# A change to a kernel

A Trainium2 kernel in raw Bass. Each change is traced through the code before it is run; then its result is given, and at the end why.

## The inputs

From the reference program:

~~~python
kernel_name = 'mk_seq_preln_d2_jaxref_r8_099da6'
~~~

The reference program's inputs, by name, type and shape:

~~~text
L0_attn_u: float32 [1, 2048, 128]
L0_attn_W_in: float32 [1064, 128]
L0_attn_conv_w: float32 [288, 1, 4]
L0_attn_conv_b: float32 [288]
L0_attn_dt_bias: float32 [8]
L0_attn_A_log: float32 [8]
L0_attn_D_param: float32 [8]
L0_attn_ln_gamma: float32 [256]
L0_attn_ln_beta: float32 [256]
L0_attn_W_gate: float32 [256, 256]
L0_attn_b_gate: float32 [256]
L0_attn_W_out: float32 [128, 512]
L0_ffn_ln1_w: float32 [128]
L0_ffn_ln1_b: float32 [128]
L0_ffn_ln2_w: float32 [128]
L0_ffn_ln2_b: float32 [128]
L0_ffn_Wqkv: float32 [128, 384]
L0_ffn_bqkv: float32 [384]
L0_ffn_Wo: float32 [128, 128]
L0_ffn_bo: float32 [128]
L0_ffn_gate_W: float32 [128, 8]
L0_ffn_fc1_w: float32 [8, 512, 128]
L0_ffn_fc1_b: float32 [8, 512]
L0_ffn_fc2_w: float32 [8, 128, 512]
L0_ffn_fc2_b: float32 [8, 128]
L1_attn_in_proj_w: float32 [128, 512]
L1_attn_in_proj_b: float32 [512]
L1_attn_conv_w: float32 [256, 1, 4]
L1_attn_conv_b: float32 [256]
L1_attn_x_proj_w: float32 [256, 288]
L1_attn_x_proj_b: float32 [288]
L1_attn_dt_proj_w: float32 [16, 256]
L1_attn_dt_proj_b: float32 [256]
L1_attn_D: float32 [256]
L1_attn_out_proj_w: float32 [256, 128]
L1_attn_out_proj_b: float32 [128]
L1_ffn_w1_w: float32 [512, 128]
L1_ffn_w1_s: float32 [512]
L1_ffn_w2_w: float32 [512, 128]
L1_ffn_w2_s: float32 [512]
L1_ffn_h1_w: float32 [512, 512]
L1_ffn_h1_s: float32 [512]
L1_ffn_h2_w: float32 [512, 512]
L1_ffn_h2_s: float32 [512]
L1_ffn_w3_w: float32 [128, 512]
L1_ffn_w3_s: float32 [128]
~~~

## The kernel

This version passes the check below. Parts that the changes do not touch are left out, as marked.

~~~python
from contextlib import ExitStack
import concourse.bass as bass
from concourse import mybir
F32 = mybir.dt.float32
F32R = mybir.dt.float32r
BF16 = mybir.dt.bfloat16
ALU = mybir.AluOpType
ACT = mybir.ActivationFunctionType
AX = mybir.AxisListType
P = 128
T = 2048
D = 128
BLK = 512
NB = T // BLK
TPB = BLK // P
# ... lines 16 to 22 left out
FC = FF // P
# ... lines 24 to 32 left out
XA, XB, BREP, CREP, DTREP, Z0A, Z0B, X0A, X0B = range(9)
PJ_ORDER = (BREP, CREP, DTREP, Z0A, Z0B, X0A, X0B, XA, XB)
PJ_ACT = (BREP, CREP, DTREP, Z0A, Z0B)
_COLS = [
    ("conv0_w", 4 * CONV), ("conv0_b", 4), ("dt_bias", 1), ("a_log", 1), ("d0", 2), ("gamma", 2), ("beta", 2),
    ("b_gate", 2), ("ln1_w", 1), ("ln1_b", 1), ("ln2_w", 1), ("ln2_b", 1), ("bq", 1), ("bk", 1),
# ... lines 39 to 42 left out
COL = {}
_n = 0
for _name, _w in _COLS:
    COL[_name] = _n
    _n += _w
NCOL = _n
class Order:
    def __init__(self, eng, sem):
        self.eng, self.sem, self.n = eng, sem, 0
    def did(self, ins):
        ins.then_inc(self.sem, 1)
        self.n += 1
        return self.n
    def wait(self, n=None):
        self.eng.wait_ge(self.sem, self.n if n is None else n)
# ... lines 58 to 61 left out
    def bank(self, *name):
        return self.banks[self.at[name] % len(self.banks)]
# ... lines 64 to 68 left out
def build(nc, a):
# ... lines 70 to 76 left out
    def sb(name, shape, dt, at=None):
        size = 4 if dt in (F32, F32R) else 2
        for s in shape[1:]:
            size *= s
        size = (size + 31) // 32 * 32
        if at is None:
            at = free[0]
            free[0] += size
        t = nc.alloc_sbuf_tensor_at(name, shape, dt, offset=at + BASE)
        t_end[name] = at + size
        return t
    t_end = {}
    BASE = (nc.sbuf_base + 31) // 32 * 32
    with ctx:
        x_tok = sb("x_tok", [P, NT, D], F32)
        cols = sb("cols", [P, NCOL], F32)
        ident = sb("ident", [P, P], F32)
        identb = sb("identb", [P, P], BF16)
        maskneg = sb("maskneg", [P, P], BF16)
        headmask = sb("headmask", [P, H0, HD0], F32)
# ... lines 97 to 102 stand in the diff
        ln_rs = sb("ln_rs", [P, 2, TPB], F32)
        xn = sb("xn", [P, TPB, D], F32)
        xT = [sb("xT_hi", [D, BLK], F32R), sb("xT_lo", [D, BLK], F32R)]
        SHARED = free[0]
        inner = sb("inner", [P, NT, D], F32)
        I_END = free[0]
        VW = HA * (HDA + 1)
        KZ_BYTES, QA_BYTES, V_BYTES = HA * BLK * 2, HA // 2 * BLK * 2, (NT * VW + 32) * 4
        KZ = [[I_END + (NB * half + b) * KZ_BYTES // 2 for b in range(NB)] for half in range(2)]
        QA = [I_END + NB * KZ_BYTES + b * QA_BYTES for b in range(NB)]
        V_AT = QA[0] + NB * QA_BYTES
        P_AT = V_AT + V_BYTES
        free[0] = KZ[0][0]
        cacc = sb("cacc", [P, 2, BLK], F32)
        wk = sb("wk", [P, CONV, DI], F32)
        assert free[0] <= KZ[0][1]
# ... lines 119 to 125 left out
        free[0] = KZ[1][0]
        convin = sb("convin", [P, 2, CONV - 1 + BLK], F32)
        free[0] = max(free[0], KZ[1][1])
        dt, cs, ecs, bdec = ([sb(f"{n}_even", [P, BLK], F32)] for n in ("dt", "cs", "ecs", "bdec"))
        free[0] = max(free[0], KZ[1][2])
        cs_bc = sb("cs_bc", [P, CS_SLOTS, H0, P], F32)
        xdt = sb("xdt", [P, 2, H0, HD0], F32)
        stmp = sb("stmp", [P, DI], F32)
        dt_tok = sb("dt_tok", [P, 2, H0], F32)
        ncs_tok = sb("ncs_tok", [P, 2, H0], F32)
        yst = sb("yst", [P, TPB, 6], F32)
        ymv = sb("ymv", [P, TPB, 2], F32)
        assert free[0] <= QA[0]
        free[0] = QA[0]
        w_raw = sb("w_raw", [P, 9 * P], F32)
        x0T = sb("x0T", [D, CONV - 1 + BLK], F32)
# ... lines 142 to 155 stand in the diff
        yn = sb("yn", [P, TPB, DI], F32)
        yg = sb("yg", [P, 2, BLK], F32)
        sg = sb("sg", [P, 2, BLK], F32)
        y2 = sb("y2", [P, 2, BLK], F32)
        tap_bc = sb("tap_bc", [P, CONV, DI], F32, at=t_end["y2"] - 4096)
        P_END = P_AT + 2 * 4 * 2 * BLK * 4
        assert free[0] <= P_END
        free[0] = P_END
        qk_parts = sb("qk_parts", [P, 2, 3, BLK], BF16)
        blank = sb("blank", [P, 2, BLK], BF16)
        free[0] = max(free[0], A_NEED)
        A_END = free[0]
        wqkv_raw = sb("wqkv_raw", [P, 3, P], F32)
        nx = sb("nx", [P, BLK], F32)
        pl_st = sb("pl_st", [P, TPB, 6], F32)
        pl_mv = sb("pl_mv", [P, TPB, 2], F32)
        pl_ve = sb("pl_ve", [P, 2, TPB], F32)
# ... lines 173 to 273 left out
        bank = [psum[:, i, :] for i in range(8)]
        s_pair = [psum[:, 0:2, :], psum[:, 2:4, :]]
        S = {n: sem(n) for n in """
            ln_var ln_rstd ln_turned ln_xn pj_act pj_dve xT_lo yn_done yg_done sg_done end_act x_mixed xT_hi
            pj_filled dec_done tok_dve turned m_done xs_ready e_done e_causal y_done state_done
            s_filled yt_filled yb_filled gate_filled out_filled conv_hist dt_done
            dt_lnd cs_done eb_done conv_done y2_done y_var y_rstd cs_saved nx_ready parts_rest
# ... lines 281 to 289 left out
            in_win in_taps wk_ready in_wg in_wo stored pool_order consts act_order a_ready dve_order consts_r
            """.split()}
        def C(name, j=0, w=1):
            return cols[:, COL[name] + j:COL[name] + j + w]
        def ln_stats_dve(o, dve, u, src, double=False, wait=True):
            for i in range(TPB):
                o.did(dve.bn_stats(ln_st[:, i, :], src[:, i, :]))
            o.wait()
            for i in range(TPB):
                o.did(dve.bn_aggr(ln_mv[:, i, :], ln_st[:, i, :]))
            o.wait()
            if double:
                o.did(dve.tensor_scalar(ln_ve[:, 1, :], ln_mv[:, :, 1], 1.0 + EPS, EPS * EPS, ALU.mult, ALU.add))
            dve.tensor_scalar(ln_ve[:, 0, :], ln_mv[:, :, 1], EPS, None, ALU.add).then_inc(S["ln_var"], 1)
            if wait:
                dve.wait_ge(S["ln_rstd"], u + 1)
        def ln_apply_dve(dve, u, src, dst, which):
            if u >= 1:
                dve.wait_ge(S["ln_turned"], u)
            for i in range(TPB):
                ins = dve.tensor_scalar(dst[:, i, :], src[:, i, :], ln_mv[:, i, 0:1], ln_rs[:, which, i:i + 1],
                                        ALU.subtract, ALU.mult)
# ... lines 312 to 337 left out
        def mixer_fills(what, b, n):
            return {("front", 0): [("x", b, 0)], ("front", 1): [("pj", b, j) for j in PJ_ORDER[0:2]],
                    ("front", 2): [("pj", b, j) for j in PJ_ORDER[2:7]], ("front", 3): [("pj", b, j) for j in PJ_ORDER[7:9]],
                    ("end", 0): [("yt", b, 0), ("yt", b, 1)], ("end", 1): [("yb", b, 0), ("yb", b, 1)],
                    ("end", 3): [("gate", b, 0), ("gate", b, 1)], ("end", 4): [("out", b, 0)],
                    ("end", 5): [("mix", b, 0)], ("prep", 1): [("px", b, 0)],
                    ("prep", 2): [("pq", b, 0), ("pk", b, 0), ("pv", b, 0)]}.get((what, n), [])
        def mixer_emptied(kind, b, j):
            if kind == "pj":
                return (S["pj_act"], 5 * b + PJ_ACT.index(j) + 1) if j in PJ_ACT else (S["xs_ready"], 4 * b + j + 3) if j <= XB \
                    else (S["pj_dve"], 2 * b + j - 6)
            return {"x": (S["xT_hi"], b + 1), "yt": (S["yn_done"], 2 * b + j + 1), "yb": (S["yg_done"], 2 * b + j + 1),
                    "gate": (S["sg_done"], 2 * b + j + 1), "out": (S["end_act"], b + 1),
                    "mix": (S["x_mixed"], b + 1), "px": (S["nx_ready"], b + 1), "pq": (S["qk_evac"], 2 * b + 1),
                    "pk": (S["qk_evac"], 2 * b + 2), "pv": (S["v_done"], b + 1)}[kind]
        ring = Fillings(bank[0:3] + bank[5:7], [name for n in range(5) for name in mixer_fills("front", 0, n)] +
                        [name for g in range(G_END) for part in mixer_parts(g) for name in mixer_fills(*part)], mixer_emptied)
        def front_pe(pe, b, part):
            if part == 0:
                ln_pe(pe, b, ring.take(pe, "x", b, 0))
            if part in (1, 2):
# ... lines 359 to 361 left out
                for j in PJ_ORDER[0:2] if part == 1 else PJ_ORDER[2:7]:
                    out = ring.take(pe, "pj", b, j)
                    pe.matmul(out[:, :], w_raw[:, j * P:(j + 1) * P], x0T[:, CONV - 1:], start=True, stop=True).then_inc(S["pj_filled"], 1)
            if part == 3:
                if b == 0:
                    pe.wait_ge(S["wk_ready"], CONV)
                for j in PJ_ORDER[7:9]:
                    out = ring.take(pe, "pj", b, j)
# ... lines 370 to 374 left out
        def chunk_front_pe(pe, g):
# ... lines 376 to 382 left out
            pe.transpose(turn_a[:, 2 * P:3 * P], bdec[b % 2][:, cc], ident[:, :]).then_inc(S["turned"], 1)
# ... lines 384 to 388 left out
            pe.matmul(turn_b[:, 2 * P:3 * P], xs[b % 2][0:NS0, 2, cc], xs[b % 2][0:NS0, 3, cc], start=True, stop=True).then_inc(S["turned"], 1)
# ... lines 390 to 406 left out
        def end_pe(pe, b, part):
            if part == 0:
                pe.wait_ge(S["y_done"], TPB * (b + 1))
                for pair in range(2):
                    out = ring.take(pe, "yt", b, pair)
# ... lines 412 to 416 left out
            elif part == 1:
                pe.wait_ge(S["yn_done"], 2 * b + 2)
                for half in range(2):
                    out = ring.take(pe, "yb", b, half)
# ... lines 421 to 423 left out
            elif part == 3:
                pe.wait_ge(S["yg_done"], 2 * b + 2)
                if b == 0:
                    pe.wait_ge(S["in_wg"], 16)
                for m in range(2):
                    out = ring.take(pe, "gate", b, m)
                    for k in range(2):
                        ins = pe.matmul(out[:, :], wg_raw[:, 2 * k + m, :], yg[:, k, :], start=(k == 0), stop=(k == 1))
                    ins.then_inc(S["gate_filled"], 1)
            elif part == 4:
                pe.wait_ge(S["pj_dve"], 2 * b + 2)
                pe.wait_ge(S["y2_done"], b + 1)
                out = ring.take(pe, "out", b, 0)
                for k in range(4):
                    src = skip[:, b % 3, k, :] if k < 2 else y2[:, k - 2, :]
                    ins = pe.matmul(out[:, :], wg_raw[:, 4 + k, :], src, start=(k == 0), stop=(k == 3))
                ins.then_inc(S["out_filled"], 1)
            elif part == 5:
                out = ring.take(pe, "mix", b, 0)
                pe.wait_ge(S["end_act"], b + 1)
                for i in range(TPB):
                    ins = pe.transpose(out[:, i * P:(i + 1) * P], dte[:, i * P:(i + 1) * P], ident[:, :])
                ins.then_inc(S["out_filled"], 1)
        def front_act(o, act, b, part):
            def pj(j):
                act.wait_ge(S["pj_filled"], 9 * b + PJ_ORDER.index(j) + 1)
                return ring.bank("pj", b, j)[:, :]
            if part == 0:
                act.wait_ge(S["ln_turned"], b + 1)
                if b == 0:
                    act.wait_ge(S["consts"], 1)
                    act.activation(x0T[:, 0:CONV - 1], one[:, 0:1].broadcast_to([P, CONV - 1]), ACT.Copy, scale=0.0)
                else:
                    act.wait_ge(S["pj_filled"], 9 * b)
                    act.wait_ge(S["xT_hi"], b)
                    o.did(act.activation(x0T[:, 0:CONV - 1], x0T[:, BLK:], ACT.Copy))
                    o.wait()
                act.activation(x0T[:, CONV - 1:], ring.bank("x", b, 0)[:, :], ACT.Copy).then_inc(S["xT_hi"], 1)
            elif part == 1:
                act.wait_ge(S["conv_hist"], b + 1)
# ... lines 464 to 484 stand in the diff
                act.wait_ge(S["cs_done"], b + 1)
                if b >= 1:
                    act.wait_ge(S["dec_done"], b)
                act.activation(ecs[b % 2][:, :], cs[b % 2][:, :], ACT.Exp)
                for c in range(TPB):
                    cc = slice(c * P, (c + 1) * P)
                    ins = act.activation(eb[:, cc], cs[b % 2][:, cc], ACT.Exp, scale=-1.0, bias=cs[b % 2][:, (c + 1) * P - 1:(c + 1) * P])
                ins.then_inc(S["eb_done"], 1)
                for n, j in enumerate((BREP, CREP)):
                    act.wait_ge(S["conv_done"], 2 * b + n + 1)
                    act.activation(xs[b % 2][:, j, :], cacc[:, n, :], ACT.Silu, bias=C("conv0_b", j)).then_inc(S["xs_ready"], 1)
                for j in (XA, XB):
                    act.activation(xs[b % 2][:, j, :], pj(j), ACT.Silu, bias=C("conv0_b", j)).then_inc(S["xs_ready"], 1)
        cs_rows = nc.dram_tensor("cs_rows", (NB, H0, BLK), F32, kind="Internal").ap()
        cs_in = [sem(f"cs_in{n}") for n in range(CS_SLOTS)]
# ... lines 500 to 514 left out
        def chunk_act(act, g):
# ... lines 516 to 520 left out
            for h in range(H0):
                ins = act.activation(edec[:, s, h, :], cs_bc[:, g % CS_SLOTS, h, :], ACT.Exp, bias=ncs_tok[:, s, h:h + 1])
                if h % 4 == 3:
                    ins.then_inc(S["e_done"], 1)
        def chunk_pool(pool, g):
            for half in range(2):
                pool.wait_ge(S["e_done"], 2 * g + half + 1)
                tile = edec[:, g % 2, 4 * half:4 * half + 4, :]
                pool.affine_select(out=tile, in_=tile, compare_op=ALU.is_ge, fill=0.0, base=0,
                                   pattern=[[0, 4], [1, P]], channel_multiplier=-1).then_inc(S["e_causal"], 1)
        def end_act(act, b, part):
            if part == 1:
                if b >= 1:
                    act.wait_ge(S["y2_done"], b)
                for half in range(2):
                    act.wait_ge(S["yb_filled"], 2 * b + half + 1)
# ... lines 537 to 548 stand in the diff
            return dve.tensor_tensor(out, value, hi.bitcast(F32), ALU.subtract)
        conv0_at = {}
        def conv0_dve(o, dve, b, taps):
            for k in taps:
                for j in range(2):
                    w = C("conv0_w", CONV * (BREP + j) + k)
                    if k == 0:
                        dve.wait_ge(S["pj_act"], 5 * b + j + 1)
                        conv0_at[j] = o.did(dve.tensor_scalar(cacc[:, j, :], convin[:, j, 0:BLK], w, None, ALU.mult))
                        continue
                    o.wait(conv0_at[j])
                    ins = dve.scalar_tensor_tensor(cacc[:, j, :], convin[:, j, k:k + BLK], w, cacc[:, j, :], ALU.mult, ALU.add)
                    if k < CONV - 1:
                        conv0_at[j] = o.did(ins)
                    else:
                        ins.then_inc(S["conv_done"], 1)
        def front_early_dve(o, dve, b, part):
            if part == 0:
                src = x_tok[:, b * TPB:(b + 1) * TPB, :]
                ln_stats_dve(o, dve, b, src)
                ln_apply_dve(dve, b, src, xn, 0)
            elif part == 2:
                dve.wait_ge(S["conv_hist"], b + 1)
                if b >= 1:
# ... lines 573 to 581 stand in the diff
                    dve.wait_ge(S["cs_saved"], 16 * (b - 1))
                for c in range(TPB):
                    cc = slice(c * P, (c + 1) * P)
                    ins = dve.tensor_tensor_scan(cs[b % 2][:, cc], one[:, 0:1].broadcast_to([P, P]), dtA[:, cc], 0.0,
                                                 ALU.mult, ALU.add)
                ins.then_inc(S["cs_done"], 1)
                conv0_dve(o, dve, b, (2, 3))
        def front_late_dve(o, dve, b, part):
            if part == 0:
                if b == 0:
                    dve.memset(convin[:, :, 0:CONV - 1], 0.0).then_inc(S["conv_hist"], 1)
                else:
                    dve.tensor_copy(convin[:, :, 0:CONV - 1], convin[:, :, BLK:BLK + CONV - 1]).then_inc(S["conv_hist"], 1)
            elif part == 2:
                if b >= 3:
                    dve.wait_ge(S["out_filled"], 2 * (b - 3) + 1)
                for n in range(2):
                    dve.wait_ge(S["pj_filled"], 9 * b + PJ_ORDER.index(X0A) + n + 1)
                    dve.wait_ge(S["pj_act"], 5 * b + 4 + n)
                    dve.tensor_tensor(skip[:, b % 3, n, :], ring.bank("pj", b, X0A + n)[:, :], sz[:, n, :], ALU.mult).then_inc(S["pj_dve"], 1)
        def front_pool(o, pool, b, part):
            if part == 0:
                ln_pool(pool, b)
            elif part == 3:
                if b >= 2:
                    pool.wait_ge(S["state_done"], TPB * (b - 1) + 1)
                pool.wait_ge(S["xs_ready"], 4 * b + 2)
                pool.wait_ge(S["eb_done"], b + 1)
                o.did(pool.tensor_tensor(bdec[b % 2][:, :], xs[b % 2][:, 2, :], eb[:, :], ALU.mult))
                pool.tensor_tensor(cdec[b % 2][:, :], xs[b % 2][:, 3, :], ecs[b % 2][:, :], ALU.mult).then_inc(S["dec_done"], 1)
        def end_pool(o, pool, b, part):
            if part == 1:
                pool.wait_ge(S["y_var"], b + 1)
                pool.tensor_tensor(ln_rs[:, 0, :], ln_ve[:, 0, :], mhalf[:, 0:TPB], ALU.pow).then_inc(S["y_rstd"], 1)
            elif part == 3:
# ... lines 617 to 623 stand in the diff
            if g >= 2:
                dve.wait_ge(S["s_filled"], g - 1)
            dve.tensor_copy(dt_tok[:, s, :], turn_a[:, 0:P:NS0]).then_inc(S["tok_dve"], 1)
            dve.tensor_scalar(ncs_tok[:, s, :], turn_a[:, P:2 * P:NS0], -1.0, None, ALU.mult).then_inc(S["tok_dve"], 1)
            dve.tensor_copy(bd_tok[:, s, :], turn_a[:, 2 * P:3 * P]).then_inc(S["tok_dve"], 1)
            dve.wait_ge(S["turned"], 2 * g + 2)
            dve.wait_ge(S["tok_dve"], 4 * g + 1)
            dve.tensor_tensor(xdt[:, s, :, :], turn_b[:, 0:2 * P].rearrange("p (h d) -> p h d", h=H0),
                              dt_tok[:, s, :].unsqueeze(2).broadcast_to([P, H0, HD0]), ALU.mult).then_inc(S["tok_dve"], 1)
        def chunk_mid_dve(dve, g):
            s = g % 2
            for half in range(2):
                hs = slice(4 * half, 4 * half + 4)
                dve.wait_ge(S["e_causal"], 2 * g + half + 1)
                dve.tensor_tensor(mdec[:, s, hs, :], edec[:, s, hs, :],
                                  turn_b[:, 2 * P:3 * P].unsqueeze(1).broadcast_to([P, 4, P]), ALU.mult).then_inc(S["m_done"], 1)
        def chunk_back_dve(o, dve, g):
# ... lines 641 to 645 left out
            for half in range(2):
                ins = dve.scalar_tensor_tensor(y_fm[b % 2][:, half, cc], xs[b % 2][:, half, cc], C("d0", half),
                                               ys_bank[:, half * P:(half + 1) * P], ALU.mult, ALU.add)
            dve.tensor_tensor(stmp[:, :], ys_bank[:, 2 * P:4 * P], headmask[:, :, :].rearrange("p h d -> p (h d)"),
                              ALU.mult).then_inc(S["y_done"], 1)
            dve.wait_ge(S["y_done"], g + 1)
            dve.scalar_tensor_tensor(state[:, (g + 1) % 2, :], state[:, g % 2, :], ecs[b % 2][:, (c + 1) * P - 1:(c + 1) * P],
                                     stmp[:, :], ALU.mult, ALU.add).then_inc(S["state_done"], 1)
        def end_early_dve(o, dve, b, part):
            if part != 1:
                return
            for i in range(TPB):
                dve.wait_ge(S["yt_filled"], 2 * b + i // 2 + 1)
                src = ring.bank("yt", b, i // 2)[:, (i % 2) * DI:(i % 2 + 1) * DI]
                o.did(dve.bn_stats(yst[:, i, :], src))
            o.wait()
            for i in range(TPB):
                o.did(dve.bn_aggr(ymv[:, i, :], yst[:, i, :]))
            o.wait()
            dve.tensor_scalar(ln_ve[:, 0, :], ymv[:, :, 1], EPS, None, ALU.add).then_inc(S["y_var"], 1)
            dve.wait_ge(S["y_rstd"], b + 1)
            if b >= 1:
                dve.wait_ge(S["yb_filled"], 2 * b)
            for i in range(TPB):
                src = ring.bank("yt", b, i // 2)[:, (i % 2) * DI:(i % 2 + 1) * DI]
                ins = dve.tensor_scalar(yn[:, i, :], src, ymv[:, i, 0:1], ln_rs[:, 0, i:i + 1], ALU.subtract, ALU.mult)
                if i % 2:
                    ins.then_inc(S["yn_done"], 1)
        def end_late_dve(o, dve, b, part):
            if part == 5:
                dve.wait_ge(S["out_filled"], 2 * b + 2)
                xb = x_tok[:, b * TPB:(b + 1) * TPB, :]
                dve.tensor_tensor(xb, ring.bank("mix", b, 0)[:, :].rearrange("p (i d) -> p i d", i=TPB), xb,
                                  ALU.add).then_inc(S["x_mixed"], 1)
        SCALE = HDA ** -0.5
        part_dram = nc.dram_tensor("qk_part_rows", (2, 3, P, T), BF16, kind="Internal").ap()
        Q_ROWS, K_ROWS = (0, 0, 1, 1, 0, 2), (0, 1, 0, 1, 2, 0)
        M_ROW = len(Q_ROWS) * HDA
        m_loaded = [sem(f"m_loaded{n}") for n in range(4)]
        ITEMS = [(b, grp) for b in range(NB) for grp in range(4)]
        def units(k):
            b, grp = ITEMS[k]
            return [(b, 4 * grp + hh, i, c) for hh in range(4) for i in range(TPB) for c in range(b + 1)]
        unit_base = [0]
        for k in range(16):
            unit_base.append(unit_base[-1] + len(units(k)))
        def unit_share(k, step):
# ... lines 693 to 698 left out
        def prep_bank(kind, b):
            return fill_bank(kind, b) if b == NB - 1 else ring.bank(kind, b, 0)
        def prep_take(pe, kind, b):
            return take(pe, kind, b) if b == NB - 1 else ring.take(pe, kind, b, 0)
# ... lines 703 to 717 left out
        def prep_act(act, b, n):
            if n == 1:
# ... lines 720 to 722 left out
                act.activation(nx[:, :], prep_bank("px", b)[:, :], ACT.Identity, scale=C("ln1_w"), bias=C("ln1_b")).then_inc(S["nx_ready"], 1)
            elif n == 2:
                for j, (kind, bias) in enumerate((("pq", "bq"), ("pk", "bk"))):
# ... lines 726 to 729 left out
                    act.activation(qk_parts[:, j, 0, :], prep_bank(kind, b)[:, :], ACT.Identity, bias=C(bias))
                    act.activation(qk_f[:, j, :], prep_bank(kind, b)[:, :], ACT.Identity, bias=C(bias)).then_inc(S["qk_evac"], 1)
            elif n == 3:
                for j in range(2):
                    act.wait_ge(S["parts_rest"], 2 * b + j + 1)
                    act.activation(qk_parts[:, j, 1, :], qk_r[:, j, :], ACT.Copy).then_inc(S["parts_mid"], 1)
        def prep_pool(o, pool, b, n):
# ... lines 737 to 740 left out
            elif n == 1:
# ... lines 742 to 745 left out
                pool.tensor_tensor(ib, ib, bo[:, :].unsqueeze(1).broadcast_to([P, TPB, D]), ALU.add).then_inc(S["bo_added"], 1)
# ... lines 747 to 756 left out
        def prep_dve(o, dve, b, n):
            u = NB + b
            src = x_tok[:, b * TPB:(b + 1) * TPB, :]
            if n == 0:
# ... lines 761 to 763 left out
                o.wait()
                for i in range(TPB):
                    o.did(dve.bn_aggr(pl_mv[:, i, :], pl_st[:, i, :]))
                o.wait()
                o.did(dve.tensor_scalar(pl_ve[:, 1, :], pl_mv[:, :, 1], 1.0 + EPS, EPS * EPS, ALU.mult, ALU.add))
                dve.tensor_scalar(pl_ve[:, 0, :], pl_mv[:, :, 1], EPS, None, ALU.add).then_inc(S["ln_var"], 1)
            elif n == 1:
                dve.wait_ge(S["ln_rstd"], u + 1)
                dve.wait_ge(S["ln_turned"], u)
                for i in range(TPB):
                    ins = dve.tensor_scalar(xn[:, i, :], src[:, i, :], pl_mv[:, i, 0:1], pl_rs[:, 1, i:i + 1],
                                            ALU.subtract, ALU.mult)
                ins.then_inc(S["ln_xn"], 1)
                for i in range(TPB):
                    ins = dve.tensor_scalar(inner[:, b * TPB + i, :], src[:, i, :], pl_mv[:, i, 0:1], pl_rs[:, 0, i:i + 1],
                                            ALU.subtract, ALU.mult)
                ins.then_inc(S["inner_ready"], 1)
            elif n == 2:
# ... lines 782 to 786 left out
                dve.tensor_tensor(v_out, prep_bank("pv", b)[:, :].rearrange("p (i h e) -> p i h e", i=TPB, e=HDA),
                                  bv[:, :].rearrange("p (h e) -> p h e", e=HDA).unsqueeze(1).broadcast_to([P, TPB, HA, HDA]),
                                  ALU.add).then_inc(S["v_done"], 1)
# ... lines 790 to 821 left out
        def prep_sp(sp):
# ... lines 823 to 827 left out
            sp.wait_ge(S["pj_act"], 5 * NB)
# ... lines 829 to 837 left out
            sp.wait_ge(S["dt_done"], NB)
# ... lines 839 to 967 left out
        def mneg_dve(o, dve, k):
# ... lines 969 to 974 left out
            dve.tensor_scalar(mneg[:, k % 2, :], mneg[:, k % 2, :], -1.0, None, ALU.mult).then_inc(S["mneg_done"], 1)
# ... lines 976 to 1019 left out
        def probs_act(act, k, kp, hh):
# ... lines 1021 to 1027 left out
            act.activation(probs[:, st % 2, hh, :, lo:], s_pair[n % 2][:, :, lo:], ACT.Exp, scale=SCALE).then_inc(S["p_done"], 1)
# ... lines 1029 to 1093 left out
        def o_copy_act(act, k):
# ... lines 1095 to 1097 left out
            act.activation(o_sb[:, :], bank[7][:, :], ACT.Copy).then_inc(S["o_copied"], 1)
# ... lines 1099 to 1117 left out
        def tail_tok_dve(dve, k):
# ... lines 1119 to 1128 left out
            dve.tensor_tensor(dst, tok[:, :, :, 0:HDA], rden[:, k % 2, :, :, :].broadcast_to([P, TPB, 4, HDA]),
                              ALU.mult).then_inc(S["on_done"], 1)
# ... lines 1131 to 1133 left out
        def tail_att_dve(dve, b):
# ... lines 1135 to 1137 left out
            dve.tensor_tensor(ib, tail_bank("att", b)[:, :].rearrange("p (i d) -> p i d", i=TPB), ib,
                              ALU.add).then_inc(S["att_done"], 1)
# ... lines 1140 to 1208 left out
        def route_act(act, kind, b):
            if kind == "nx":
# ... lines 1211 to 1214 left out
                act.activation(nx2f[:, :], tail_bank("route_x", b)[:, :], ACT.Identity, scale=C("ln2_w"),
                               bias=C("ln2_b")).then_inc(S["nx2_ready"], 1)
            elif kind == "ex":
                act.wait_ge(S["lgm_done"], b + 1)
                act.activation(ex8[:, :, :], lg[:, :, :], ACT.Exp).then_inc(S["ex8_done"], 1)
            else:
                act.wait_ge(S["gT_filled"], b + 1)
                act.activation(gT[:, b * BLK:(b + 1) * BLK], tail_bank("route_gT", b)[0:NE, :], ACT.Copy).then_inc(S["gT_done"], 1)
        def route_stats_dve(o, dve, b):
            dve.wait_ge(S["att_done"], b + 1)
            ln_stats_dve(o, dve, 2 * NB + b, inner[:, b * TPB:(b + 1) * TPB, :], wait=False)
# ... lines 1226 to 1237 left out
        def route_top2_dve(o, dve, b):
# ... lines 1239 to 1249 left out
            o.wait(n_max - 1)
            o.did(dve.tensor_tensor(equal[:, :, :, :], equal[:, :, :, :], lower8[:, :, :].unsqueeze(1).broadcast_to(shape), ALU.mult))
            o.wait(n_max)
            dve.tensor_tensor(lg[:, :, :], lg[:, :, :], lgm[:, :, :].broadcast_to([P, TPB, NE]), ALU.subtract).then_inc(S["lgm_done"], 1)
            o.wait()
            o.did(dve.tensor_tensor(above[:, :, :, :], above[:, :, :, :], equal[:, :, :, :], ALU.add))
            o.wait()
            o.did(dve.tensor_reduce(rank[:, :, :], above[:, :, :, :], AX.X, ALU.add))
            o.wait()
        def route_gates_dve(o, dve, b):
            dve.wait_ge(S["ex8_done"], b + 1)
            o.did(dve.scalar_tensor_tensor(rank[:, :, :], rank[:, :, :], 1.5, ex8[:, :, :], ALU.is_lt, ALU.mult))
            o.wait()
            o.did(dve.tensor_reduce(lgm[:, :, 0], rank[:, :, :], AX.X, ALU.add))
            o.wait()
            o.did(dve.reciprocal(lgm[:, :, 0], lgm[:, :, 0]))
            o.wait()
            if b >= 1:
                dve.wait_ge(S["gT_filled"], b)
            dve.tensor_tensor(gates[:, :, :], rank[:, :, :], lgm[:, :, :].broadcast_to([P, TPB, NE]),
                              ALU.mult).then_inc(S["gates_done"], 1)
# ... lines 1271 to 1292 left out
        def experts_act(act, n):
# ... lines 1294 to 1296 left out
            for m in range(FC):
                act.wait_ge(S["hid_filled"], FC * n + m + 1)
                act.activation(hid[:, n % HID_SLOTS, m, :], moe_fill.bank("hid", n, m)[:, :], ACT.Gelu,
                               bias=C("fc1_b", FC * e + m)).then_inc(S["gelu_done"], 1)
        def experts_dve(dve, n):
            dve.wait_ge(gate_in[n % G_SLOTS], 16 * (n // G_SLOTS + 1))
            for half in range(2):
                dve.wait_ge(S["gelu_done"], FC * n + FC // 2 * (half + 1))
                part = hid[:, n % HID_SLOTS, FC // 2 * half:FC // 2 * (half + 1), :]
                dve.tensor_tensor(part, part, gate_bc[n % G_SLOTS][:, :].unsqueeze(1).broadcast_to([P, FC // 2, BLK]),
                                  ALU.mult).then_inc(S["hid_gated"], 1)
        def split_weights_act(act, e):
            act.wait_ge(slot_in[e % EW_SLOTS], 16 * (e // EW_SLOTS + 1))
            act.activation(ew_hi[e % EW_SLOTS][:, :, :], ew_raw[e % EW_SLOTS][:, 0:FC, :], ACT.Copy).then_inc(S["ew_split_hi"], 1)
# ... lines 1311 to 1355 left out
        def experts_copy_act(act, b):
# ... lines 1357 to 1359 left out
            act.activation(moe_sb[:, b % 2, :], bank[b][:, :], ACT.Copy).then_inc(S["moe_copied"], 1)
        def experts_add_dve(dve, b):
            dve.wait_ge(S["moe_turned"], b + 1)
            xb = x_tok[:, b * TPB:(b + 1) * TPB, :]
            dve.tensor_tensor(xb, moe_fill.bank("turn", b, 0)[:, :].rearrange("p (i d) -> p i d", i=TPB), xb,
                              ALU.add).then_inc(S["moe_added"], 1)
# ... lines 1366 to 1430 left out
        def inner_pool(pool, b):
            xb, ib = (t[:, b * TPB:(b + 1) * TPB, :] for t in (x_tok, inner))
            pool.wait_ge(S["att_done"], b + 1)
            pool.tensor_tensor(xb, xb, ib, ALU.add)
        def moe_pool(o, pool):
            pool.wait_ge(S["s_scores"], 4 * step_base[14])
            o.did(pool.memset(lower8[:, :, :], 1.0))
            o.wait()
# ... lines 1439 to 1527 left out
        def scan_front_act(o, act, b, part):
            if part == "apply":
# ... lines 1530 to 1532 left out
                for i in range(TPB):
                    ins = act.activation(xn[:, i, :], x_tok[:, b * TPB + i, :], ACT.Identity, scale=ln_rs[:, 0, i:i + 1],
                                         bias=ln_nb[:, i:i + 1])
                ins.then_inc(S["ln_xn"], 1)
            elif part == "hi":
# ... lines 1538 to 1540 left out
                act.activation(x1T[:, :], scan_bank("x", b, 0)[:, :], ACT.Copy).then_inc(S["xT_hi"], 1)
            elif part == "x":
                if b >= 1:
                    act.wait_ge(S["conv_done"], 2 * NB + 2 * b)
                    act.activation(cin1[:, :, 0:CONV - 1], cin1[:, :, BLK:BLK + CONV - 1], ACT.Copy).then_inc(S["conv_hist"], 1)
                act.wait_ge(S["conv_hist"], NB + b + 1)
                for j in range(2):
                    act.wait_ge(S["c_in_filled"], 4 * b + j + 1)
                    act.activation(cin1[:, j, CONV - 1:], scan_bank("in", b, j)[:, :], ACT.Identity,
                                   bias=C("in1_b", j)).then_inc(S["c_in_read"], 1)
            elif part == "tap":
                for j in range(2):
# ... lines 1553 to 1556 left out
                    act.activation(scan_bank("cv", b, j)[:, :], cin1[:, j, 0:BLK], ACT.Identity,
                                   scale=C("conv1_w", CONV * j)).then_inc(S["c_tap"], 1)
            elif part == "z":
                if b >= 2:
                    act.wait_ge(S["y1_ready"], b - 1)
                for j in range(2):
                    act.wait_ge(S["c_in_filled"], 4 * b + j + 3)
                    act.activation(sz1[b % 2][:, j, :], scan_bank("in", b, 2 + j)[:, :], ACT.Silu,
                                   bias=C("in1_b", 2 + j)).then_inc(S["c_in_read"], 1)
            elif part == "xc":
                for j in range(2):
# ... lines 1568 to 1570 left out
                    act.activation(xc[:, j, :], scan_bank("cv", b, j)[:, :], ACT.Silu, bias=C("conv1_b", j)).then_inc(S["xc_ready"], 1)
            elif part == "u":
                if b >= 2:
                    act.wait_ge(S["c_out_filled"], b - 1)
                for m in range(2):
                    act.wait_ge(S["c_u_filled"], 2 * b + m + 1)
                    act.activation(u1[:, b % 2, m, :], scan_bank("u", b, m)[:, :], ACT.Identity,
                                   bias=C("xu_b", m)).then_inc(S["c_u_read"], 1)
            elif part == "db":
# ... lines 1580 to 1583 left out
                act.activation(dB[:, :], scan_bank("db", b, 0)[:, :], ACT.Identity,
                               bias=C("xdB_b")).then_inc(S["c_db_read"], 1)
            elif part == "dt":
                for m in range(2):
                    act.wait_ge(S["c_dt_filled"], 2 * b + m + 1)
                    act.activation(dv1[:, m, :], scan_bank("dt", b, m)[:, :], ACT.Identity,
                                   bias=C("dt1_b", m)).then_inc(S["c_dt_read"], 1)
            elif part == "abs":
                act.wait_ge(S["c_dt_read"], 2 * b + 2)
                o.did(act.activation(da1[:, :, :], dv1[:, :, :], ACT.Abs))
                o.wait()
                abs_done[b] = o.did(act.activation(da1[:, :, :], da1[:, :, :], ACT.Exp, scale=-1.0))
            else:
                act.wait_ge(S["act_order"], abs_done[b])
                act.activation(da1[:, :, :], da1[:, :, :], ACT.Ln, bias=one[:, 0:1]).then_inc(S["dt_lnd"], 1)
        conv1_at = {}
        abs_done = {}
        def scan_front_dve(o, dve, b, part):
            if part == "stats":
# ... lines 1603 to 1605 left out
                o.wait()
                for i in range(TPB):
                    o.did(dve.bn_aggr(ln_mv[:, i, :], ln_st[:, i, :]))
                o.wait()
                if b == 0:
                    dve.memset(cin1[:, :, 0:CONV - 1], 0.0).then_inc(S["conv_hist"], 1)
                o.did(dve.tensor_scalar(ln_ve[:, 1, :], ln_mv[:, :, 0], -1.0, None, ALU.mult))
                o.wait()
                dve.tensor_scalar(ln_ve[:, 0, :], ln_mv[:, :, 1], EPS, None, ALU.add).then_inc(S["ln_var"], 1)
            elif part in ("conv0", "conv1"):
                for k in (1, 2) if part == "conv0" else (3,):
                    for j in range(2):
                        acc = scan_bank("cv", b, j)[:, :]
                        if k == 1:
                            dve.wait_ge(S["c_tap"], 2 * b + j + 1)
                        else:
                            o.wait(conv1_at[j])
                        ins = dve.scalar_tensor_tensor(acc, cin1[:, j, k:k + BLK], C("conv1_w", CONV * j + k), acc, ALU.mult, ALU.add)
                        if k < CONV - 1:
                            conv1_at[j] = o.did(ins)
# ... lines 1626 to 1632 stand in the diff
                o.did(dve.scalar_tensor_tensor(delta[:, b % 2, :, :], dv1[:, :, :], 0.0, da1[:, :, :], ALU.max, ALU.add))
            else:
                o.wait()
                for m in range(2):
                    dve.wait_ge(S["c_u_read"], 2 * b + m + 1)
                    dve.scalar_tensor_tensor(du[:, b % 2, m, :], scan_bank("u", b, m)[:, :], C("xu_b", m), delta[:, b % 2, m, :],
                                             ALU.add, ALU.mult).then_inc(S["delta_ready"], 1)
        def state_sum_pe(pe, b, n):
            pe.wait_ge(S["scanned"], NS1 * b + n + 1)
            if n == 0 and b >= 1:
                pe.wait_ge(S["y1_ready"], b)
            for j in range(2):
                ins = pe.matmul(bank[j][:, :], ident[:, :], hst[:, (NS1 * b + n) % HBUF, j, :], start=(n == 0), stop=(n == NS1 - 1))
            ins.then_inc(S["summed"], 1)
        def state_act(act, b, n):
            k = NS1 * b + n
# ... lines 1649 to 1652 left out
            act.activation(decay[k % 2], delta[:, b % 2, :, :], ACT.Exp, scale=-float(n + 1)).then_inc(S["decay_done"], 1)
# ... lines 1654 to 1677 left out
        def state_pool(pool, b, n):
# ... lines 1679 to 1687 left out
            pool.tensor_tensor(drive[:, k % DRIVE_SLOTS, :, :], du[:, b % 2, :, :], rows.unsqueeze(1).broadcast_to([P, 2, BLK]),
                               ALU.mult).then_inc(S["drive_done"], 1)
        def scan_front_pool(o, pool, b, part):
            pool.wait_ge(S["ln_var"], LN_C + b + 1)
            o.did(pool.tensor_tensor(ln_rs[:, 0, :], ln_ve[:, 0, :], mhalf[:, 0:TPB], ALU.pow))
            o.wait()
            pool.tensor_tensor(ln_nb[:, :], ln_ve[:, 1, :], ln_rs[:, 0, :], ALU.mult).then_inc(S["ln_rstd"], 1)
        def state_dve(o, dve, b, n):
# ... lines 1696 to 1701 left out
            for j in range(2):
                init = 0.0 if b == 0 else hlast[:, n, j:j + 1]
                ins = dve.tensor_tensor_scan(hst[:, k % HBUF, j, :], decay[k % 2][:, j, :], drive[:, k % DRIVE_SLOTS, j, :], init,
                                             ALU.mult, ALU.add)
            ins.then_inc(S["scanned"], 1)
        def state_last_act(act, b, n):
            k = NS1 * b + n
            act.wait_ge(S["scanned"], k + 1)
            act.activation(hlast[:, n, :], hst[:, k % HBUF, :, BLK - 1], ACT.Copy).then_inc(S["hlast_done"], 1)
        def scan_y_dve(o, dve, b):
            dve.wait_ge(S["summed"], NS1 * (b + 1))
            u = u1[:, b % 2, :, :]
            for j in range(2):
                n = o.did(dve.scalar_tensor_tensor(bank[j][:, :], u[:, j, :], C("d1", j), bank[j][:, :], ALU.mult, ALU.add))
            for j in range(2):
                o.wait(n - 1 + j)
                ins = dve.tensor_tensor(u[:, j, :], bank[j][:, :], sz1[b % 2][:, j, :], ALU.mult)
# ... lines 1719 to 1728 left out
        def scan_post_dve(dve, b):
            dve.wait_ge(S["c_out_filled"], b + 1)
            xb = x_tok[:, b * TPB:(b + 1) * TPB, :]
            dve.tensor_tensor(xb, scan_bank("out", b, 0)[:, :].rearrange("p (i d) -> p i d", i=TPB), xb,
                              ALU.add).then_inc(S["c_mixed"], 1)
# ... lines 1734 to 1777 left out
        def scan_bias_pool(pool, b):
            pool.wait_ge(S["c_mixed"], b + 1)
            xb = x_tok[:, b * TPB:(b + 1) * TPB, :]
            pool.tensor_tensor(xb, xb, out1_b[:, :].unsqueeze(1).broadcast_to([P, TPB, D]), ALU.add).then_inc(S["x1_done"], 1)
# ... lines 1782 to 1847 left out
        def net_hi_act(act, b):
            act.wait_ge(S["ln_turned"], LN_D + b + 1)
            act.activation(xT[0][:, :], net_fill.bank("x", b, 0)[:, :], ACT.Copy).then_inc(S["xT_hi"], 1)
        def net_act(act):
            act.wait_ge(S["c_mixed"], NB)
            net_hi_act(act, 0)
            for b in range(NB):
                for m in range(HC):
# ... lines 1856 to 1858 left out
                    act.activation(fa[:, m % 2, :], net_fill.bank("w1", b, m)[:, :], ACT.Silu,
                                   scale=C("w1_s", m)).then_inc(S["f_a_done"], 1)
                for m in range(HC):
                    act.wait_ge(S["f_prod"], HC * b + m + 1)
                    act.activation(fhs[0][:, 0, m, :], fh[:, m, :], ACT.Copy).then_inc(S["f_hi"], 1)
                for l, scale in enumerate(("h1_s", "h2_s")):
                    for m in range(HC):
# ... lines 1866 to 1868 left out
                        act.activation(fh[:, m, :], src, ACT.Gelu, scale=C(scale, m))
                        act.activation(fhs[0][:, l + 1, m, :], src, ACT.Gelu, scale=C(scale, m)).then_inc(S["f_g_hi"], 1)
# ... lines 1871 to 1875 left out
                act.activation(fo[:, b % 2, :], net_fill.bank("w3", b, 0)[:, :], ACT.Identity, scale=C("w3_s")).then_inc(S["f_o_done"], 1)
# ... lines 1877 to 1884 left out
        def net_add_dve(dve, b):
            src = x_tok[:, b * TPB:(b + 1) * TPB, :]
            dve.wait_ge(S["f_turned"], b + 1)
            dve.tensor_tensor(src, net_fill.bank("turn", b, 0)[:, :].rearrange("p (i d) -> p i d", i=TPB), src,
                              ALU.add).then_inc(S["f_added"], 1)
        def net_dve(o, dve):
            net_lo_dve(dve, 0)
            for b in range(NB):
                for m in range(HC):
# ... lines 1894 to 1897 left out
                    dve.scalar_tensor_tensor(fh[:, m, :], net_fill.bank("w2", b, m)[:, :], C("w2_s", m), fa[:, m % 2, :],
                                             ALU.mult, ALU.mult).then_inc(S["f_prod"], 1)
# ... lines 1900 to 1920 left out
        def fweights_act(act, c):
            act.wait_ge(fw_in[c % 2], 16 * (c // 2 + 1))
            act.activation(fw[0][:, 4 * c:4 * c + 4, :], fw_raw[:, c % 2, :, :], ACT.Copy).then_inc(S["fw_hi"], 1)
# ... lines 1924 to 1928 left out
        def _(sp):
            sp.dma_start(x_tok[:, :, :], a["x"].rearrange("b (i p) d -> p (b i) d", p=P)).then_inc(S["in_x"], 16)
            sp.dma_start(cols[:, :], a["cols"]).then_inc(S["in_x"], 16)
            sp.dma_start(w_raw[:, :], a["win"]).then_inc(S["in_win"], 16)
            sp.dma_start(tap_bc[:, :, :].rearrange("p k m -> p (k m)"), a["taps"].partition_broadcast(P)).then_inc(S["in_taps"], 16)
            sp.dma_start(wg_raw[:, :, :], a["wgo"].rearrange("p (j m) -> p j m", m=P)).then_inc(S["in_wg"], 16)
# ... lines 1935 to 1949 left out
        def _(pool):
# ... lines 1951 to 1955 left out
            o.did(pool.memset(one[:, :], 1.0))
            o.wait()
# ... lines 1958 to 1963 left out
            o.wait()
# ... lines 1965 to 1969 left out
            for k in range(CONV):
                pool.tensor_tensor(wk[:, k, :], w_raw[:, 0:DI], tap_bc[:, k, :], ALU.mult).then_inc(S["wk_ready"], 1)
            pool.memset(v9[:, :], 1.0).then_inc(S["v_ones"], 1)
            o.did(pool.memset(blank[:, :, :], 1.0))
            o.wait()
# ... lines 1975 to 1977 left out
            o.wait()
# ... lines 1979 to 1982 left out
                front_pool(o, pool, 0, n)
            for g in range(G_END):
                if g < G:
                    chunk_pool(pool, g)
                for what, b, n in sorted(mixer_parts(g), key=lambda part: part[2] != 0):
                    if what == "front":
                        front_pool(o, pool, b, n)
                    elif what == "prep":
                        prep_pool(o, pool, b, n)
                    else:
                        end_pool(o, pool, b, n)
            for n in range(4):
                prep_pool(o, pool, NB - 1, n)
            moe_pool(o, pool)
        @block.scalar
# ... lines 1998 to 2003 stand in the diff
            for g in range(G_END):
                if g < G:
                    chunk_act(act, g)
                for what, b, n in mixer_parts(g):
                    if what == "front":
                        front_act(o, act, b, n)
                    elif what == "prep":
                        prep_act(act, b, n)
                    else:
                        end_act(act, b, n)
            act.wait_ge(S["x_mixed"], NB)
            attention_act(act)
            moe_act(o, act)
            scan_act(o, act)
            net_act(act)
        @block.vector
        def _(dve):
# ... lines 2021 to 2025 left out
            dve.tensor_scalar(a_neg[:, :], a_neg[:, :], -1.0, None, ALU.mult).then_inc(S["consts_r"], 1)
# ... lines 2027 to 2083 left out
def host_layout(x):
# ... lines 2085 to 2121 left out
    put = {
        "conv0_w": np.concatenate(conv, 1), "conv0_b": np.stack(convb, 1),
        "dt_bias": np.repeat(x["L0_attn_dt_bias"], NS0)[:, None], "a_log": np.repeat(x["L0_attn_A_log"], NS0)[:, None],
        "d0": vec(np.repeat(x["L0_attn_D_param"], HD0), 2), "gamma": vec(x["L0_attn_ln_gamma"], 2),
        "beta": vec(x["L0_attn_ln_beta"], 2), "b_gate": vec(x["L0_attn_b_gate"], 2),
# ... lines 2127 to 2137 left out
    out["cols"] = np.concatenate([put[n] for n, _ in _COLS], 1)
# ... lines 2139 to 2151 left out
~~~

## The check

Each version is built for the chip and then run in the instruction-level simulator with its race detector on. The run must end, and the outputs must be finite and agree with the reference within bounds. A version can fail by a data race, a semaphore race, a deadlock, NaN or inf, wrong values, a read of memory that it has not written, or a refusal by the build. The simulator fills memory that was never written with NaN and refuses most reads of bytes that still belong to an earlier tile.

## Change 1, to the kernel above

~~~diff
--- before.py
+++ after.py
@@ -97,6 +97,7 @@
         mhalf = sb("mhalf", [P, 8], F32)
         one = sb("one", [P, 1], F32)
         a_neg = sb("a_neg", [P, 1], F32)
+        half_gate = sb("half_gate", [P, 2], F32)
         ln_st = sb("ln_st", [P, TPB, 6], F32)
         ln_mv = sb("ln_mv", [P, TPB, 2], F32)
         ln_ve = sb("ln_ve", [P, 2, TPB], F32)
@@ -142,14 +143,12 @@
         dtA = sb("dtA", [P, BLK], F32)
         y_fm_even = sb("y_fm_even", [P, 2, BLK], F32)
         cdec = [sb("cdec_even", [P, BLK], F32)]
-        dtv = sb("dtv", [P, BLK], F32)
         skip = sb("skip", [P, 3, 2, BLK], F32)
         state = sb("state", [P, 2, DI], F32)
         bd_tok = sb("bd_tok", [P, 2, P], F32)
         assert free[0] <= V_AT, (free[0], V_AT)
         free[0] = P_AT
         wg_raw = sb("wg_raw", [P, 8, P], F32)
-        dta = sb("dta", [P, BLK], F32)
         dte = sb("dte", [P, BLK], F32)
         eb = sb("eb", [P, BLK], F32)
         sz = sb("sz", [P, 2, BLK], F32)
@@ -464,21 +463,16 @@
                 for j in (BREP, CREP):
                     act.activation(convin[:, j - BREP, CONV - 1:], pj(j), ACT.Copy).then_inc(S["pj_act"], 1)
             elif part == 2:
-                if b >= 1:
-                    act.wait_ge(S["dt_done"], b)
-                act.activation(dtv[:, :], pj(DTREP), ACT.Identity, bias=C("dt_bias")).then_inc(S["pj_act"], 1)
+                if b >= 2:
+                    act.wait_ge(S["dt_done"], b - 1)
+                    act.wait_ge(S["turned"], 2 * TPB * (b - 1))
+                o.did(act.activation(dt[b % 2][:, :], pj(DTREP), ACT.Exp, bias=C("dt_bias")))
+                o.wait()
+                act.activation(dt[b % 2][:, :], dt[b % 2][:, :], ACT.Ln, bias=one[:, 0:1]).then_inc(S["pj_act"], 1)
                 if b >= 1:
                     act.wait_ge(S["pj_dve"], 2 * b)
                 for n, j in enumerate((Z0A, Z0B)):
                     act.activation(sz[:, n, :], pj(j), ACT.Silu).then_inc(S["pj_act"], 1)
-                act.wait_ge(S["pj_act"], 5 * b + 3)
-                o.did(act.activation(dta[:, :], dtv[:, :], ACT.Abs))
-                o.wait()
-                if b >= 3:
-                    act.wait_ge(S["out_filled"], 2 * (b - 3) + 2)
-                o.did(act.activation(dte[:, :], dta[:, :], ACT.Exp, scale=-1.0))
-                o.wait()
-                act.activation(dta[:, :], dte[:, :], ACT.Ln, bias=one[:, 0:1]).then_inc(S["dt_lnd"], 1)
             elif part == 3:
                 if b >= 2:
                     act.wait_ge(S["state_done"], TPB * (b - 1) + 1)
@@ -537,12 +531,16 @@
                     act.activation(yg[:, half, :], ring.bank("yb", b, half)[:, :], ACT.Identity,
                                    scale=C("gamma", half), bias=C("beta", half)).then_inc(S["yg_done"], 1)
             elif part == 3:
+                if b == 0:
+                    act.wait_ge(S["in_wg"], 16)
+                    act.activation(wg_raw[:, 6:8, :], wg_raw[:, 6:8, :], ACT.Copy, scale=0.5)
                 for m in range(2):
                     act.wait_ge(S["gate_filled"], 2 * b + m + 1)
-                    act.activation(sg[:, m, :], ring.bank("gate", b, m)[:, :], ACT.Sigmoid,
-                                   bias=C("b_gate", m)).then_inc(S["sg_done"], 1)
+                    act.activation(sg[:, m, :], ring.bank("gate", b, m)[:, :], ACT.Tanh, scale=0.5,
+                                   bias=half_gate[:, m:m + 1]).then_inc(S["sg_done"], 1)
             elif part == 4:
-                act.wait_ge(S["dt_lnd"], min(b + 3, NB))
+                if b >= 1:
+                    act.wait_ge(S["out_filled"], 2 * b)
                 act.wait_ge(S["out_filled"], 2 * b + 1)
                 act.activation(dte[:, :], ring.bank("out", b, 0)[:, :], ACT.Copy).then_inc(S["end_act"], 1)
         def lo_part(dve, out, value, hi):
@@ -573,9 +571,7 @@
                     dve.wait_ge(S["xs_ready"], 4 * b)
                 conv0_dve(o, dve, b, (0, 1))
             elif part == 3:
-                dve.wait_ge(S["dt_lnd"], b + 1)
-                o.did(dve.scalar_tensor_tensor(dt[b % 2][:, :], dtv[:, :], 0.0, dta[:, :], ALU.max, ALU.add))
-                o.wait()
+                dve.wait_ge(S["pj_act"], 5 * b + 3)
                 dve.tensor_scalar(dtA[:, :], dt[b % 2][:, :], a_neg[:, 0:1], None, ALU.mult).then_inc(S["dt_done"], 1)
                 dve.wait_ge(S["dt_done"], b + 1)
                 if b >= 2:
@@ -617,7 +613,7 @@
                 pool.wait_ge(S["sg_done"], 2 * b + 2)
                 if b >= 1:
                     pool.wait_ge(S["out_filled"], 2 * (b - 1) + 1)
-                pool.tensor_tensor(y2[:, :, :], sg[:, :, :], yg[:, :, :], ALU.mult).then_inc(S["y2_done"], 1)
+                pool.scalar_tensor_tensor(y2[:, :, :], sg[:, :, :], 1.0, yg[:, :, :], ALU.add, ALU.mult).then_inc(S["y2_done"], 1)
         def chunk_front_dve(dve, g):
             s = g % 2
             dve.wait_ge(S["turned"], 2 * g + 1)
@@ -1626,7 +1622,7 @@
                         else:
                             ins.then_inc(S["conv_done"], 1)
             elif part == "delta":
-                dve.wait_ge(S["dt_lnd"], NB + b + 1)
+                dve.wait_ge(S["dt_lnd"], b + 1)
                 if b >= 2:
                     dve.wait_ge(S["decay_done"], NS1 * (b - 1))
                     dve.wait_ge(S["drive_done"], NS1 * (b - 1))
@@ -1998,6 +1994,7 @@
         def _(act):
             o = Order(act, S["act_order"])
             act.wait_ge(S["in_x"], 32)
+            act.activation(half_gate[:, :], cols[:, COL["b_gate"]:COL["b_gate"] + 2], ACT.Copy, scale=0.5)
             act.activation(a_neg[:, :], C("a_log"), ACT.Exp).then_inc(S["a_ready"], 1)
             for n in range(5):
                 front_act(o, act, 0, n)
~~~

### Trace

1. Hunks in order.
 - Adds `half_gate` [P,2] F32, 32 bytes after padding.
 - Removes `dtv` from the QA overlay and `dta` from the P overlay, 2048 bytes per partition each. Later tensors in each overlay move down.
 - ACT front part 2 computes softplus into `dt[b % 2]` as Exp then Ln, with waits on `dt_done` and `turned`. The Abs/Exp/Ln chain and its `dt_lnd` increment go.
 - ACT end part 3 scales `wg_raw[:, 6:8, :]` by 0.5 once. The gate becomes Tanh with `half_gate`.
 - ACT end part 4 waits on `out_filled` instead of `dt_lnd`.
 - DVE part 3 waits `pj_act` and no longer writes `dt`.
 - Pool forms `y2` with `scalar_tensor_tensor`.
 - Scan "delta" waits `dt_lnd` at b+1.
 - The ACT prologue writes `half_gate`.

2. Values of the softplus. The old result is max(v,0) + ln(1+exp(-|v|)); the new one is ln(exp(v)+1) with v = psum + dt_bias. These are equal. Overflow needs v near 88; the inputs' range is not printed, but a dt projection of layer-normalised data is far from that. For very negative v, 1+exp(v) rounds to 1 in absolute terms near 1e-7, as before. No value fault is visible.

3. Values of the gate. sigmoid(x) = 0.5(1 + tanh(x/2)). Tanh receives 0.5*psum + 0.5*b_gate, and `y2` = (tanh + 1)*yg, twice the old value. The out matmul uses `wg_raw[:, 4 + k, :]`; k = 2, 3 take `y2`, so indices 6 and 7, exactly the halved ones. k = 0, 1 use `skip` with 4 and 5, untouched. The halving is under `b == 0`, so it happens once. Algebra closes.

4. Is the halved weight ordered against the PE? Gate matmuls read indices 2k+m = 0..3, disjoint from 6:8. The first out matmul waits `y2_done >= 1`. Pool gives that after `sg_done >= 2`, which ACT raises from Tanh instructions behind the weight scaling on its FIFO queue. ACT waits `in_wg >= 16` before the scaling, so the DMA has landed. The ordering is transitive.

5. `half_gate`: written after `in_x >= 32`, which covers both `x_tok` and `cols`. The read is same-engine. The Trainium skill warns that consecutive instructions on one engine do not make a read-after-write safe without a semaphore. Between them stands `o.did(... ACT.Exp ...)`, `o.wait()` in front part 2, b = 0: a later ACT instruction's completion is waited for, and ACT is FIFO. Long before end part 3 the bytes are in place.

6. `dt` hazards, by block.
 - b = 0 and 1: slots 0 and 1, first use, no wait needed.
 - b = 2 reuses slot 0: `dt_done >= 1` means the DVE has read `dt[0]` for `dtA`. `turned >= 8` means both increments of chunks 0..3; each chunk's first increment is on the `bdec` transpose into `turn_a`. The sibling transpose lines are left out, but both increments of the four chunks are covered.
 - b = 3: `dt_done >= 2`, `turned >= 16`, block 1 complete.
 Inside a block, Exp then `o.wait()` then Ln in place; Ln's `pj_act` is number 5b+3. DVE waits 5b+3 and reads. The PE's transposes of `dt` sit in left-out lines; `cs_done`, raised by the DVE behind that wait, leads through ACT's `eb_done` to Pool's `dec_done` and so to `bdec`.

7. `pj_act` counts: two convin copies, one Ln, two Silu, still 5 per block. The ring releases DTREP at 5b+3, after the Exp that reads its bank. `skip` waits 5b+4 and 5b+5, the two Silu. `one` is ready through `consts` in part 0. Counts agree.

8. Can the new ACT wait on `turned` stall for ever? At b = 2 it needs chunks 0..3 turned. Those depend on fronts 0 and 1, both earlier on ACT. `mixer_parts` is left out, yet front 2 belongs while block 1's chunks run, and ACT's own `chunk_act` for block 0 already uses `ncs_tok`, made behind `turned`. No cycle shows. DVE's new wait is satisfied earlier than the old one.

9. Removed `o.wait()` on DVE: did it guard `dtA` against the previous scan? For b = 1 the scan of b = 0 precedes `conv0_dve (2, 3)`, whose k = 3 waits for k = 2, issued after that scan. So the scan is complete before `dtA` is rewritten.

10. `dte`: its remaining writer is end part 4. At b = 1 `out_filled >= 2` means mix 0's transposes have read it; then 3 for out 1. At b = 3, 6 then 7. Clean. `dt_lnd` now has only the scan's increments, 1..NB, matching `b + 1`.

11. Pool's new instruction: three SBUF tensors F32, immediate 1.0, no PSUM operand. The Trainium skill does not list this op for Pool nor forbid it; it remains a small build risk. `y2` reuse keeps its `out_filled` wait.

12. Layout. P overlay: `tap_bc` is anchored to `t_end["y2"] - 4096`; CONV*DI*4 = 4096, exactly `y2`, so it moves with it. Both asserts only gain room. QA overlay, from QA[0]: w_raw to 4608, x0T to 6688, dtA to 8736, y_fm_even to 12832, cdec to 14880. `skip` formerly began at 16928 and now at 14880. With 16 heads a QA block is 8192 bytes, so QA[1] spans 8192..16384. `skip` slot 0 now lies partly in QA[1], where before it lay in QA[2] and QA[3]. Slot 0 is read last by out of block 3, `out_filled` 7. Does the load of QA[1] wait that long? The waits around it in `prep_sp` are left out, apart from `pj_act` 5*NB and `dt_done` NB. The printed lines decide nothing here; it stays open.

13. Weighing: arithmetic, counts and ordering close. The riskiest new access that can be traced is ACT's write of `dt[b % 2]`, closed by `act.wait_ge(S["turned"], 2 * TPB * (b - 1))`. The open point is a possible race between the QA[1] load and `skip`, resting on unseen lines; the Pool op comes after it. The forecast is a pass, with a data race as the main alternative.

Verdict before the run: it passes the check (chance of passing: 70 in 100).

### Result

The version was refused by the build.

~~~text
ValueError: I-901: Engine Pool is invalid for TensorScalarPtr instruction. Must be DVE. A scalar_tensor_tensor runs only on the Vector engine (DVE), and the compiler refuses the program. Use nc.vector.scalar_tensor_tensor
  line 2146, in kernel: build(nc, tensors)
  line 1945, in build: @block.gpsimd
  line 1989, in _: end_pool(o, pool, b, n)
  line 616, in end_pool: pool.scalar_tensor_tensor(y2[:, :, :], sg[:, :, :], 1.0, yg[:, :, :], ALU.add, ALU.mult).then_inc(S["y2_done"], 1)
~~~

## Trying a fix

Step 11 named this build risk. I-901 refuses line 616, `pool.scalar_tensor_tensor` in `end_pool`, which change 1 put there; it is the only printed Pool use. Pool already runs `tensor_tensor`, so sg*yg, then adding yg behind a wait, supplies (sg + 1)*yg there.

~~~diff
--- before.py
+++ after.py
@@ -614,5 +614,7 @@
                 if b >= 1:
                     pool.wait_ge(S["out_filled"], 2 * (b - 1) + 1)
-                pool.scalar_tensor_tensor(y2[:, :, :], sg[:, :, :], 1.0, yg[:, :, :], ALU.add, ALU.mult).then_inc(S["y2_done"], 1)
+                o.did(pool.tensor_tensor(y2[:, :, :], sg[:, :, :], yg[:, :, :], ALU.mult))
+                o.wait()
+                pool.tensor_tensor(y2[:, :, :], y2[:, :, :], yg[:, :, :], ALU.add).then_inc(S["y2_done"], 1)
         def chunk_front_dve(dve, g):
             s = g % 2
~~~

Both operations are forms that Pool already builds. `o.wait()` orders the add behind the product, and `y2_done` still rises once per block, after the last reads of `sg` and `yg`. The extra `pool_order` count is kept by `Order`. What the refusal may have hidden is the open point of step 12: `skip` slot 0 now reaches into QA[1], whose load rests on unseen waits. That remains the main risk. Chance of passing: 70 in 100.

The patched version failed with a data race.

~~~text
RaceCondition: Single-core race (core 0)
READ(skip_89) without proper synchronization with prior op WRITE(qa_122) that updates parts_loaded_odd to 64, but this READ only waited on parts_loaded_odd >= 0. The prior op is SDMA packets on HWDGE queue of SP (qSPDynamicHW) engines 0,1,2,3,4,5,6,7,8,9,10,11,12,13,14,15 (#78 on engine 0).
Prior Instruction I-319 :  SP DMACopy out=[dt.bfloat16@qa_122_set+790528:[[16384, 16], [512, 8], [1, 512]]] in=[dt.bfloat16@blank_102_set+49664:[[1024, 16], [0, 8], [1, 512]]] queue=qSPDynamicHW mode=Copy oob_is_err=True cce_op=AluOpType.bypass single_packet=False ant_dge_precooked=False  update:S[parts_loaded_odd]+=16
[cut]
~~~

### A second try, on top of the first

The first fault is gone: the build passes, and the race that it hid shows, step 12's open point. I-319's destination has rows of 16384 elements and offset 790528 = 48*16384 + 4096, so partition 48, byte 8192: QA[1], bytes 8192..16384. The prior writer is this `blank` copy on SP. Without `dtv`, `skip` starts at 14880 instead of 16928, so slot 0 overlaps QA[1] by 1504 bytes. The reader is likely the out matmul of block 3, which uses slot 3 % 3 = 0; the message is cut before it. The removed `dtv` line set it off. Slot 0 has to lie outside QA[1]. Starting `skip` at QA[2] supplies that and keeps `dtv` removed; a later load would need left-out waits.

~~~diff
--- before.py
+++ after.py
@@ -144,4 +144,5 @@
         y_fm_even = sb("y_fm_even", [P, 2, BLK], F32)
         cdec = [sb("cdec_even", [P, BLK], F32)]
+        free[0] = max(free[0], QA[2])
         skip = sb("skip", [P, 3, 2, BLK], F32)
         state = sb("state", [P, 2, DI], F32)
~~~

From QA[0], `skip` now spans 16384..28672, `state` ends at 30720 and `bd_tok` at 31744, below 32768, so the assert holds. Slot 0 stays inside QA[2], as in the passing kernel, and `state` and `bd_tok` remain in QA[3]. QA[1] again holds only tensors that it held before. The remaining risk is another hidden fault, such as the shifted P overlay or a value error in the gate or softplus. Chance of passing: 85 in 100.

The patched version passed the check.

The runs confirm both faults closed: the build takes the two Pool `tensor_tensor` instructions, and no race is reported with `skip` at QA[2]; the patched version was not run on a chip. The waits before the load of QA[2] are left out, so that they cover `skip` slot 0 rests on the runs that passed, of the first kernel and of this one. It cures both faults and keeps the change. It gives up the fused Pool instruction, for two with a wait, and 1504 of the bytes that `dtv` freed. By the message the fused form could instead go on `dve`, with its waits moved there.

## Why change 1 failed

The refusal depends on engine and instruction kind alone: the compiler takes `scalar_tensor_tensor` on the Vector engine and not on Pool. The rule comes from the message; no operand, semaphore value or schedule enters. Before the change, a plain two-input product on Pool protected the line, and every printed `scalar_tensor_tensor` was issued on `dve`.

The second rule concerns overlays. Where tensors share bytes, the load of the later one has to be ordered behind the last use of the earlier one. A wait written for one neighbour need not cover a tensor that a removed line lets slide into the same bytes. Before the change, the 2048 bytes of `dtv` kept `skip` out of QA[1]; the load there was not ordered against the read of `skip` that the message reports.

On a chip. The build refuses this version, so no program exists and nothing reaches a chip.

The trace in hindsight. The forecast was wrong at step 11. It reached the right instruction and then wrote "it remains a small build risk". It checked memory, dtype and the immediate, and let the missing rule pass as likely legality. The printed code gave a sign: every other `scalar_tensor_tensor` goes to `dve`, while the printed Pool compute is `tensor_tensor`, `memset` and `affine_select`. That pattern is no proof, but it made this new pairing of engine and instruction the place to rank first.

Step 12 errs once: `skip` slot 0 formerly ran from 16928 to 21024, inside QA[2] (16384 to 24576) alone; slots 1 and 2 are the ones that reach QA[3], slot 1 in part (24576 to 25120). Its new position and the overlap with QA[1] recount correctly. The question that the step left open was a real fault, hidden by the refusal: the run after the first patch reported the race. So step 13 named both places where the version fails, and its forecast of a pass gave them too little weight.

Step 8's placement of `mixer_parts` is an assumption.

To carry over. When a change gives an engine a new kind of instruction, check that the engine may issue it at all: the compiler takes a `scalar_tensor_tensor` on the Vector engine only, whatever the operands. When a change removes a tensor from an overlay, recount which later loads the tensors behind it now share bytes with.
